# A change to a kernel

A Trainium2 kernel in raw Bass. Each change is traced through the code before it is run; then its result is given, and at the end why.

## The inputs

From the reference program:

~~~python
kernel_name = 'mk_vit_tower_d1_tok_img1024_r4_d0eb12'
~~~

The reference program's inputs, by name, type and shape:

~~~text
x: float32 [8, 3, 256, 256]
L0_tok_scharr: float32 [2, 1, 3, 3]
L0_attn_Wq: float32 [256, 256]
L0_attn_bq: float32 [256]
L0_attn_Wk: float32 [256, 256]
L0_attn_bk: float32 [256]
L0_attn_Wv: float32 [256, 256]
L0_attn_bv: float32 [256]
L0_attn_Wp: float32 [16, 16]
L0_ffn_ln_gamma: float32 [256]
L0_ffn_ln_beta: float32 [256]
L0_ffn_fc1_q: int32 [256, 1024]
L0_ffn_fc1_scales: float32 [2, 1024]
L0_ffn_fc1_bias: float32 [1024]
L0_ffn_fc2_q: int32 [1024, 256]
L0_ffn_fc2_scales: float32 [8, 256]
L0_ffn_fc2_bias: float32 [256]
~~~

## The kernel

This version passes the check below. Parts that the changes do not touch are left out, as marked.

~~~python
import concourse.bass as bass
from concourse import mybir
from contextlib import ExitStack
def vit_tower_kernel(nc, x, scharr, Wq, bq, Wk, bk, Wv, bv, Wp, ln_gamma, ln_beta,
                     fc1_q, fc1_scales, fc1_bias, fc2_q, fc2_scales, fc2_bias, out):
    fp32 = mybir.dt.float32
    fp32r = mybir.dt.float32r
    i32 = mybir.dt.int32
    ALU = mybir.AluOpType
    ACT = mybir.ActivationFunctionType
    AX = mybir.AxisListType
    P = 128
    B, C, N, E = x.shape
    NT = N // P
    KE = E // P
    D = Wp.shape[0]
    HEADS = E // D
    HPT = P // D
    F = fc1_q.shape[1]
    FT = F // P
    PAIRS = B // 2
    COLS = 2 * N
    EPS = 1e-5
    GRAY = (0.2989, 0.587, 0.114)
# ... lines 25 to 30 stand in the diff
    OROWS = 32
    SLOTS = B * UNITS
    AHEAD = 10
    GROUPS = B * 4
# ... lines 35 to 38 left out
    base = (nc.sbuf_base + 63) // 64 * 64
    def at(name, kb, shape, dt):
        size = 4
        for n in shape[1:]:
            size *= n
        assert base + int(kb * KB) + size <= nc.sbuf_usable_end, name
        return nc.alloc_sbuf_tensor_at(name, shape, dt, offset=base + int(kb * KB))
    hid = at("hid", 0, [P, PAIRS, NT, 2, E], fp32)
    ident = at("ident", 16, [P, P], fp32)
    stats = at("stats", 16.5, [P, 4, 6], fp32)
    mv = at("mv", 16.625, [P, 4, 2], fp32)
    rstd = at("rstd", 16.75, [P, 4], fp32)
    mhalf = at("mhalf", 16.8125, [P, 4], fp32)
    vareps = at("vareps", 16.875, [P, 4], fp32)
# ... lines 53 to 58 left out
    qk_bias = at("qk_bias", 17.5, [P, 2, KE], fp32)
    qk_bcol = at("qk_bcol", 17.5625, [P, 2, KE], fp32)
# ... lines 61 to 71 stand in the diff
    picked = at("picked", 18.5625, [P, 4], fp32)
    negrow = at("negrow", 18.75, [NCOL, 2, N], fp32r)
# ... lines 74 to 77 left out
    negsplit = at("negsplit", 24.125, [P, NT, NCOL], fp32)
    vals = at("vals", 25, [P, B, NT, HEADS * VW + 16], fp32)
# ... lines 80 to 89 stand in the diff
    xt_h = at("xt_h", 103.25, [P, KE, COLS], fp32r)
    xt_l = at("xt_l", 107.25, [P, KE, COLS], fp32r)
    qk_h = at("qk_h", 111.25, [P, 4, COLS], fp32r)
    qk_l = at("qk_l", 119.25, [P, 4, COLS], fp32r)
# ... lines 94 to 110 stand in the diff
    probs = at("probs", 43, [P, PBUF, NT * N], fp32)
# ... lines 112 to 128 left out
    qk_dram = nc.dram_tensor("qk_parts", [PAIRS, 2, 2, E, COLS], fp32).ap()
# ... lines 130 to 135 left out
    with ctx:
        def sem(name):
            return ctx.enter_context(nc.semaphore(name))
        bank = [ctx.enter_context(nc.psum_tensor(f"bank{r}", [P, COLS], fp32)) for r in range(8)]
        p2 = bank[3:7]
# ... lines 141 to 147 stand in the diff
        s_x = [sem(f"x_loaded{r}") for r in range(XBUF)]
        s_wraw = sem("ffn_weights_loaded")
        s_small = sem("small_loaded")
        s_masks = sem("masks_ready")
        s_ident = sem("identity_ready")
        s_diag = sem("wp_diagonal_ready")
        s_zero = sem("zeroed")
        s_halom = sem("halo_mask_ready")
# ... lines 156 to 165 stand in the diff
        s_fold = sem("w_folded")
        s_wready = sem("qkv_weights_ready")
        s_dv = sem("vector_chain")
# ... lines 169 to 176 left out
        s_rstd = sem("rstd_ready")
        s_xn = sem("xn_ready")
        s_fill = [sem(f"filled{r}") for r in range(4)]
        s_free = [sem(f"freed{r}") for r in range(4)]
# ... lines 181 to 205 left out
        s_f2 = sem("fc2_done")
# ... lines 207 to 213 stand in the diff
                turns.extend(("tok", p + 1, i) for i in range(2 if p >= 0 else 4))
            if p >= 0:
                if p + 1 < PAIRS:
                    turns.extend(("xt", p, kf) for kf in range(KE))
                    turns.extend(("tok", p + 1, i) for i in (2, 3))
                for i in range(6):
                    turns.append(("qkv", p, i))
                    if (p, i) == XT_LAST:
                        turns.extend(("xt", p + 1, kf) for kf in range(KE))
        turn = {key: n for n, key in enumerate(turns)}
        last_turns = [[key for key in turns if turn[key] % 4 == r][-1] for r in range(4)]
        def turn_bank(key):
            return bank[4 + turn[key] % 4]
        def wait_filled(eng, key):
            n = turn[key]
            eng.wait_ge(s_fill[n % 4], n // 4 + 1)
        def wait_freed(eng, key):
            n = turn[key]
            if n >= 4:
                eng.wait_ge(s_free[n % 4], n // 4)
# ... lines 234 to 236 left out
        def filled(key):
            return s_fill[turn[key] % 4]
        def freed(key):
            return s_free[turn[key] % 4]
# ... lines 241 to 257 left out
        for key in turns:
# ... lines 259 to 277 left out
        ebank, before, held = {}, {}, {}
        wide = max(n for n, key in enumerate(entries) if key[0] == "head") + 1
        for n, key in enumerate(entries):
# ... lines 281 to 296 left out
        def wait_room(eng, *keys):
            used = sorted((before[key] for key in keys if before[key]), key=lambda key: entry[key])
# ... lines 299 to 302 left out
        LN_AT = (SLOTS - 32, SLOTS - 10)
# ... lines 304 to 309 stand in the diff
            def load_x(b):
# ... lines 311 to 313 left out
            def store_qk(p, i):
                op, m = QKV[i]
                wait_read(eng, ("qkv", p, i))
                for part, src in enumerate((qk_h, qk_l)):
                    eng.dma_start(qk_dram[p, op, part, m * P:(m + 1) * P, :], src[:, i, :].bitcast(fp32)).then_inc(s_store[i], 16)
            def load_qk(p, m, k):
                r = p % 2
                op, slot, v = k // 6, k // 2 % 3, k % 2
                part = ((0, 1, 0), (0, 0, 1))[op][slot]
                dst = (qs, ks)[op]
                first = HALF * v + slot
                src = qk_dram[p, op, part, m * P:(m + 1) * P, :].rearrange("(u v d) t -> v d u t", v=2, d=D)[v]
# ... lines 326 to 329 left out
            def load_ffn(layer, part):
                q, sc, tiles = ((fc1_q, fc1_scales, KE), (fc2_q, fc2_scales, FT))[layer]
                lo, hi = (part % 2) * tiles // 2, (part % 2 + 1) * tiles // 2
                n = KE * F // tiles
                if part < 2:
                    src = q.rearrange("(k p) n -> p k n", p=P)[:, lo:hi]
                    eng.dma_start(wraw[:, lo * n:hi * n].rearrange("p (k n) -> p k n", k=hi - lo), src).then_inc(s_wraw, 16)
                else:
                    src = sc[lo:hi].rearrange("(a g) n -> a (g n)", a=1).broadcast_to([P, (hi - lo) * n])
                    eng.dma_start(wscale[:, lo * n:hi * n], src).then_inc(s_wraw, 16)
            eng.dma_start(s_all[:], scharr.rearrange("k o a b -> o (k a b)").broadcast_to([P, 18])).then_inc(s_scharr, 16)
# ... lines 341 to 344 left out
            eng.dma_start(wp_rep[:], Wp.unsqueeze(0).broadcast_to([HPT, D, D])).then_inc(s_wpd, 16)
            for i, src in enumerate((bq, bk)):
# ... lines 347 to 352 stand in the diff
            for dst, src in ((gamma, ln_gamma), (beta, ln_beta), (b1col, fc1_bias)):
                eng.dma_start(dst[:], src.rearrange("(m p) -> p m", p=P), allow_slow_non_contiguous=True).then_inc(s_small, 16)
            eng.dma_start(b2[:], fc2_bias.rearrange("(a n) -> a n", a=1).broadcast_to([P, E])).then_inc(s_small, 16)
            for b in range(4, B):
# ... lines 357 to 364 stand in the diff
                    load_qk(0, m, k)
            for i in range(4):
                store_qk(1, i)
            eng.wait_ge(s_glp, B - 2)
# ... lines 369 to 385 left out
            for s in range(SLOTS):
                for p in (2, 3):
                    first = UNITS * (2 * p - 3) + 4
# ... lines 389 to 410 left out
        def _(eng):
            chain = [0]
            def link(ins):
                chain[0] += 1
                ins.then_inc(s_pl, 1)
                eng.wait_ge(s_pl, chain[0])
            eng.memset(ident[:], 0.0).then_inc(s_zero, 1)
# ... lines 418 to 449 stand in the diff
                                   base=0, pattern=[[-D, HPT], [0, D]], channel_multiplier=1))
            eng.affine_select(out=diag, in_=diag, compare_op=ALU.is_ge, fill=0.0,
                              base=D - 1, pattern=[[D, HPT], [0, D]], channel_multiplier=-1).then_inc(s_diag, 1)
            def gray_low(b):
                p = b // 2
                eng.wait_ge(s_grayh, b + 1)
                if p >= 2:
                    wait_filled(eng, ("tok", p - 2, 3))
                eng.tensor_tensor(gray_l[:, p % 2, :, b % 2, 1:E + 1], gray[:, b % 2],
                                  gray_h[:, p % 2, :, b % 2, 1:E + 1].bitcast(fp32), ALU.subtract).then_inc(s_glp, 1)
# ... lines 460 to 467 stand in the diff
                if u >= 1:
                    wait_entry(eng, ("neg", (u - 1) // 2, (u - 1) % 2))
                src = negmax[:, b % 2, half * 4:(half + 1) * 4].rearrange("p u v t -> p v t u")
                hi, lo = ([negsplit[:, :, HALF * v + 4 * part:HALF * v + 4 * part + 4] for v in range(2)] for part in range(2))
                for v in range(2):
                    ins = eng.tensor_scalar(hi[v].bitcast(fp32r), src[:, v], 1.0, 0.0, ALU.mult, ALU.add)
                link(ins)
                for v in range(2):
                    ins = eng.tensor_tensor(lo[v], src[:, v], hi[v], ALU.subtract)
                ins.then_inc(s_split, 1)
            def add_attention(b, t):
# ... lines 479 to 481 left out
                eng.tensor_tensor(h, h, att[:, u % 2, :], ALU.add).then_inc(s_h2, 1)
# ... lines 483 to 597 left out
        def _(eng):
            chain = [0]
            def link(ins):
                chain[0] += 1
# ... lines 602 to 626 stand in the diff
                eng.wait_ge(s_gray0, b + 1)
                link(eng.scalar_tensor_tensor(out=g, in0=xr[:, b % XBUF, 1], scalar=GRAY[1], in1=g, op0=ALU.mult, op1=ALU.add))
                eng.scalar_tensor_tensor(out=g, in0=xr[:, b % XBUF, 2], scalar=GRAY[2], in1=g, op0=ALU.mult, op1=ALU.add).then_inc(s_gray, 1)
            def gray_low(b):
                p = b // 2
# ... lines 632 to 676 stand in the diff
            def weights(op):
                scale = Q_SCALE if op == 0 else 1.0
                eng.wait_ge(s_fold, op + 1)
                folded = bank[2 + op][:, :].rearrange("p (k n) -> p k n", k=KE)
                cols = slice(op * E, (op + 1) * E)
                link(eng.tensor_scalar(wqk_h[:, :, cols], folded, scale, None, ALU.mult))
                eng.scalar_tensor_tensor(out=wqk_l[:, :, cols], in0=folded, scalar=scale, in1=wqk_h[:, :, cols].bitcast(fp32),
                                         op0=ALU.mult, op1=ALU.subtract).then_inc(s_wready, 1)
                eng.wait_ge(s_fold, 3)
                eng.tensor_scalar(qk_bias[:, op], bank[0][:, KE * op:KE * (op + 1)], scale, None, ALU.mult).then_inc(s_wready, 1)
            def edges(p, t):
                wait_read(eng, ("tok", p, 2 * t))
                wait_read(eng, ("tok", p, 2 * t + 1))
                h = hid[:, p, t].rearrange("p b e -> p (b e)")
                eng.tensor_tensor(h, h, absd[:, t], ALU.add).then_inc(s_edges, 1)
            def moments(src, st, m, done, js=range(4)):
                for j in js:
                    ins = eng.bn_stats(st[:, j, :], src[:, j // 2, j % 2, :])
                link(ins)
                for j in js:
                    ins = eng.bn_aggr(m[:, j, :], st[:, j, :])
                ins.then_inc(done, 1)
# ... lines 699 to 712 stand in the diff
                h, l = norms_of(p)
                eng.tensor_tensor(l[:, kf], turn_bank(key)[:, :], h[:, kf].bitcast(fp32), ALU.subtract).then_inc(freed(key), 1)
            def qkv_out(p, i):
                key = ("qkv", p, i)
                if QKV[i] is None:
                    b = 2 * p + i - 4
                    wait_filled(eng, key)
                    for t in range(NT):
                        dst = vals[:, b, t, 0:HEADS * VW].rearrange("p (h v) -> p h v", v=VW)[:, :, 0:D]
                        src = turn_bank(key)[:, t * E:(t + 1) * E].rearrange("p (h d) -> p h d", d=D)
# ... lines 723 to 725 left out
                    ins.then_inc(freed(key), 1)
# ... lines 727 to 766 left out
            def nt_parts(p, kf):
# ... lines 768 to 778 left out
                eng.tensor_scalar(ntf[:, kf], entry_bank(key)[:, :], gamma[:, kf:kf + 1], beta[:, kf:kf + 1], ALU.mult, ALU.add).then_inc(s_done, 1)
                wait_drained(eng, key)
                link(eng.tensor_copy(nt_h[:, p % 2, kf], ntf[:, kf]))
                eng.tensor_tensor(nt_l[:, p % 2, kf], ntf[:, kf], nt_h[:, p % 2, kf].bitcast(fp32), ALU.subtract).then_inc(s_nt, 1)
            def y_low(n):
                p, f = n // FT, n % FT
                eng.wait_ge(s_silu, n + 1)
                eng.tensor_tensor(y_l[:, p % 2, f], yf[:, n % 2], y_h[:, p % 2, f].bitcast(fp32), ALU.subtract).then_inc(s_y, 1)
            def add_residual(p, j):
# ... lines 788 to 792 left out
                eng.tensor_tensor(osb[:, h, b * E:(b + 1) * E], bank[4 + j][:, 0:E], hid[:, p, h, b, :], ALU.add).then_inc(s_osb, 1)
            edges(0, 0)
# ... lines 795 to 802 stand in the diff
                more = p + 1 < PAIRS
                if more:
                    edges(p + 1, 0)
                if more:
                    for kf in range(KE):
                        xt_low(p, kf)
                    for i in range(2):
                        if ("tok", p + 1, i) in HEAD_AT:
                            largest(HEAD_AT["tok", p + 1, i])
# ... lines 812 to 815 left out
                    tok_moments(p + 1, 1)
# ... lines 817 to 829 stand in the diff
                        for kf in range(KE):
# ... lines 831 to 853 left out
            for j in range(4):
# ... lines 855 to 870 stand in the diff
                    eng.wait_ge(s_glv, b - 1)
                elif b >= 4:
                    eng.wait_ge(s_glp, b - 3)
                eng.activation(gray[:, b % 2], xr[:, b % XBUF, 0], ACT.Copy, scale=GRAY[0]).then_inc(s_gray0, 1)
            def gray_high(b):
                p = b // 2
                eng.wait_ge(s_gray, b + 1)
# ... lines 878 to 897 stand in the diff
                if p == PAIRS - 1:
                    wait_filled(eng, ("tok", p, 3))
                elif p >= 1:
                    wait_filled(eng, ("qkv", p - 1, 5))
                eng.activation(norms_of(p)[0][:, kf], turn_bank(key)[:, :], ACT.Copy).then_inc(s_hi, 1)
            def qk_high(p, i):
# ... lines 904 to 908 left out
                eng.activation(qk_h[:, i], turn_bank(key)[:, :], ACT.Identity, bias=qk_bias[:, op, m:m + 1]).then_inc(s_hi, 1)
            def exp_head(n):
                eng.wait_ge(s_p2, n // 2 + 1)
                if n == 0:
                    eng.wait_ge(s_gray, B)
# ... lines 914 to 916 left out
            def neg_rows(b, half):
                key = ("neg", b, half)
                wait_entry(eng, key)
                if b >= 1:
                    eng.wait_ge(s_p2, UNITS * (b - 1) + 4 * (half + 1))
                eng.activation(negrow[:, half], entry_bank(key)[0:NCOL, 0:N], ACT.Copy).then_inc(s_neg, 1)
            def copy_av(G):
# ... lines 924 to 926 left out
                eng.activation(otr_of(G), av[:, 0:N], ACT.Copy).then_inc(s_ot, 1)
            def silu(n):
                p, f = n // FT, n % FT
                src = bank[F1_BANKS[n % 3]][:, :]
# ... lines 931 to 933 left out
                eng.activation(y_h[:, p % 2, f], src, ACT.Silu, bias=b1col[:, f:f + 1])
                if n >= 2:
# ... lines 936 to 970 stand in the diff
                if p == 0:
                    eng.wait_ge(s_wready, 5)
                if p == PAIRS - 1:
# ... lines 974 to 981 stand in the diff
                exp_head(2 * s + 1)
# ... lines 983 to 986 left out
            eng.activation(unused[:], ident[:, 0:1], ACT.Silu)
# ... lines 988 to 991 left out
        def _(eng):
            def product(dst, pairs, more_after=False, first=True):
                steps = [(l, r) for (lh, ll), (rh, rl) in pairs for l, r in ((lh, rh), (ll, rh), (lh, rl))]
# ... lines 995 to 1020 stand in the diff
            def xt(p, kf):
                key = ("xt", p, kf)
                wait_freed(eng, key)
                if kf == 0:
                    eng.wait_ge(s_xn, NT * (p + 1))
                for b in range(2):
                    for t in range(NT):
                        c = (NT * b + t) * P
                        ins = eng.transpose(turn_bank(key)[:, c:c + P], xn[:, t, b, kf * P:(kf + 1) * P], ident[:])
                ins.then_inc(filled(key), 1)
# ... lines 1031 to 1050 left out
            def scores_by_query(k):
# ... lines 1052 to 1056 left out
                for t in range(NT):
                    for v in range(2):
                        rows = slice(HALF * v, HALF * v + SPLIT)
# ... lines 1060 to 1063 left out
            def scores_by_key(s):
# ... lines 1065 to 1077 left out
                for v in range(2):
                    rows = slice(HALF * v, HALF * v + SPLIT)
                    eng.matmul(p2[(n + v) % 4][:, :].rearrange("p (t n) -> p t n", t=NT), pick[rows, u % 4:u % 4 + 1].broadcast_to([SPLIT, P]),
                               negrow[rows, u // 4].unsqueeze(1).broadcast_to([SPLIT, NT, N]), start=True, stop=False)
                for t in range(NT):
                    for v in range(2):
                        rows = slice(HALF * v, HALF * v + SPLIT)
# ... lines 1085 to 1146 left out
            def fc2(p, f, js=range(4)):
                eng.wait_ge(s_y, FT * p + f + 1)
                if f == 0 and p == 0:
                    eng.wait_ge(s_w2r, 4)
                    eng.wait_ge(s_exp, B * HEADS)
                    eng.wait_ge(s_ot, GROUPS)
                for j in js:
                    if f == 0 and p >= 1:
                        eng.wait_ge(s_osb, 4 * (p - 1) + j + 1)
                    rows = slice(j * P, (j + 1) * P)
                    ins = product(bank[4 + j][:, 0:E], [((y_h[:, p % 2, f, rows], y_l[:, p % 2, f, rows]), (w2_h[:, f], w2_l[:, f]))],
# ... lines 1158 to 1163 stand in the diff
                for m in range(KE):
                    for kf in range(KE):
# ... lines 1166 to 1175 stand in the diff
                for kf in range(KE):
# ... lines 1177 to 1185 left out
            def behind(*key):
                if key in NEG_AT:
                    neg(0, NEG_AT[key])
                if key in HEAD_AT:
                    scores_by_query(HEAD_AT[key])
# ... lines 1191 to 1204 stand in the diff
                    qkv(p, i)
                    behind("qkv", p, i)
                    if (p, i) == XT_LAST:
                        for kf in range(KE):
                            xt(p + 1, kf)
# ... lines 1210 to 1260 left out
~~~

## The check

Each version is built for the chip and then run in the instruction-level simulator with its race detector on. The run must end, and the outputs must be finite and agree with the reference within bounds. A version can fail by a data race, a semaphore race, a deadlock, NaN or inf, wrong values, a read of memory that it has not written, or a refusal by the build. The simulator fills memory that was never written with NaN and refuses most reads of bytes that still belong to an earlier tile.

## Change 1, to the kernel above

~~~diff
--- before.py
+++ after.py
@@ -25,6 +25,7 @@
     Q_SCALE = float(D) ** -0.5
     SPLIT = 3 * D
     HALF = P // 2
+    HROWS = 27
     NCOL = HALF + SPLIT
     UNITS = HEADS // 2
     VW = D + 1
@@ -61,11 +62,6 @@
     gamma = at("gamma", 17.6875, [P, KE], fp32)
     beta = at("beta", 17.75, [P, KE], fp32)
     b1col = at("b1col", 17.8125, [P, FT], fp32)
-    halo_m = at("halo_m", 17.9375, [P, NT, 3], fp32)
-    halo_p = at("halo_p", 18, [P, NT, 2, 3], fp32)
-    halo_w = at("halo_w", 18.0625, [P, NT * 2], fp32)
-    halo_wh = at("halo_wh", 18.125, [P, NT * 2], fp32r)
-    halo_wl = at("halo_wl", 18.1875, [P, NT * 2], fp32)
     s_all = at("s_all", 18.25, [P, 18], fp32)
     unused = at("unused", 18.375, [P, 1], fp32)
     pick = at("pick", 18.5, [P, 4], fp32r)
@@ -80,10 +76,20 @@
     xr = at("xr", 43, [P, XBUF, C, NT, E], fp32)
     gray_h = at("gray_h", 67, [P, 2, NT, 2, E + 2], fp32r)
     gray_l = at("gray_l", 75.125, [P, 2, NT, 2, E + 2], fp32r)
-    band_h = at("band_h", 83.25, [P, 2, 3, P], fp32r)
-    band_l = at("band_l", 86.25, [P, 2, 3, P], fp32r)
-    halo = at("halo", 89.25, [96, B, E], fp32r)
-    halo_b = at("halo_b", 97.25, [96, NT, 2, P], fp32r)
+    band_h = at("band_h", 83.25, [P, 3, 2, HALF], fp32r)
+    band_l = at("band_l", 84.75, [P, 3, 2, HALF], fp32r)
+    halo_m = at("halo_m", 86.25, [HROWS, 3, 3], fp32)
+    halo_p = at("halo_p", 86.3125, [HROWS, 2, 4, 3], fp32)
+    halo_w = at("halo_w", 86.4375, [HROWS, 2, 4], fp32)
+    halo_wh = at("halo_wh", 86.5, [HROWS, 2, 4], fp32r)
+    halo_wl = at("halo_wl", 86.5625, [HROWS, 2, 4], fp32)
+    halo_ws = at("halo_ws", 86.625, [HROWS, 2, 4], fp32)
+    second = at("second", 86.6875, [HROWS, 9], fp32)
+    is_low = at("is_low", 86.75, [HROWS, 1], fp32)
+    is_high = at("is_high", 86.8125, [HROWS, 1], fp32)
+    nmean_a = at("nmean_a", 86.875, [P, 4], fp32)
+    shift_a = at("shift_a", 86.9375, [P, 4], fp32)
+    halo_b = at("halo_b", 97.25, [HROWS, NT, 2, P], fp32r)
     xt2_h = at("xt2_h", 89.25, [P, KE, COLS], fp32r)
     xt2_l = at("xt2_l", 93.25, [P, KE, COLS], fp32r)
     xn = at("xn", 99.25, [P, NT, 2, E], fp32)
@@ -94,17 +100,19 @@
     wqk_h = at("wqk_h", 127.25, [P, KE, 3 * E], fp32r)
     wqk_l = at("wqk_l", 133.25, [P, KE, 3 * E], fp32r)
     bv2 = at("bv2", 139.25, [P, NT, E], fp32)
-    masks = at("masks", 141.25, [P, 3, P], fp32)
+    masks = at("masks", 141.25, [P, 3, HALF], fp32)
     qs = at("qs", 143, [P, 2, UNITS, COLS], fp32r)
     ks = at("ks", 175, [P, 2, UNITS, COLS], fp32r)
-    halo_x = at("halo_x", 143, [32, B, E], fp32)
+    halo_x = at("halo_x", 143, [3 * NT * B, C, E], fp32)
+    halo_g = at("halo_g", 146, [3 * NT * B, E], fp32)
+    halo_h = at("halo_h", 147, [3 * NT * B, E], fp32r)
+    halo_l = at("halo_l", 148, [3 * NT * B, E], fp32r)
+    halo = at("halo", 191, [HROWS, NT, B, E], fp32r)
     wsrc = at("wsrc", 151, [P, 2, KE, E], fp32)
     wtr = at("wtr", 155, [P, 2, KE * E], fp32)
     gray = at("gray", 159, [P, 2, NT, E], fp32)
     absd = at("absd", 163, [P, NT, COLS], fp32)
-    bandp = at("bandp", 163, [P, 2, 3, P], fp32)
-    band = at("band", 167, [P, 3, P], fp32)
-    band1 = at("band1", 173, [P, 3, P], fp32)
+    band = at("band", 167, [P, 3, 2, HALF], fp32)
     wv_src = at("wv_src", 170, [P, KE, E], fp32)
     wp_diag = at("wp_diag", 172, [P, P], fp32)
     wp_rep = at("wp_rep", 172.5, [P, D], fp32)
@@ -141,7 +149,8 @@
         av = bank[7]
         s_scharr = sem("scharr_loaded")
         s_cleared = sem("cleared")
-        s_halo = sem("halo_loaded")
+        s_halo_x = sem("halo_loaded")
+        s_halo = sem("halo_stacked")
         s_wsrc = sem("wq_wk_loaded")
         s_wld = sem("wv_loaded")
         s_wpd = sem("wp_loaded")
@@ -156,10 +165,7 @@
         s_border = sem("gray_borders_zeroed")
         s_pick = sem("pick_ready")
         s_band = sem("band_ready")
-        s_bandp = sem("second_band_parts_ready")
-        s_band1 = sem("second_band_ready")
-        s_halo_h = sem("halo_high_ready")
-        s_halo_l = sem("halo_low_ready")
+        s_halo_g = sem("halo_split")
         s_halo_b = sem("halo_bands_ready")
         s_wt = sem("w_transposed")
         s_wtc = sem("w_transpose_copied")
@@ -207,7 +213,7 @@
         s_osb = sem("out_rows_ready")
         s_out = [sem("out_stored0"), sem("out_stored1")]
         QKV = [(0, 0), (1, 0), (0, 1), (1, 1), None, None]
-        XT_LAST = (PAIRS - 2, 3)
+        XT_LAST = (PAIRS - 2, 4)
         turns = []
         for p in range(-1, PAIRS):
             if p + 1 < PAIRS:
@@ -304,6 +310,12 @@
         F1_BANKS = (2, 1, 3)
         N3_MADE = {FT * (p - 1) + kf: (p, kf) for p in range(1, PAIRS) for kf in range(KE)}
         N3_READ = {n + 2: key for n, key in N3_MADE.items()}
+        def stack_halo(eng, dx):
+            lo, hi = max(0, 1 - dx), E - max(0, dx - 1)
+            for part, src in enumerate((halo_h, halo_h, halo_l)):
+                first = 9 * part + dx
+                eng.dma_start(halo[first:first + 7:3, :, :, lo:hi].rearrange("r t b w -> r (t b) w").bitcast(fp32),
+                              src[:, lo + dx - 1:hi + dx - 1].bitcast(fp32)).then_inc(s_halo, 16)
         block = ctx.enter_context(nc.Block())
         @block.sync
         def _(eng):
@@ -347,6 +359,10 @@
                 eng.dma_start(qk_bcol[:, i, :], src.rearrange("(m p) -> p m", p=P), allow_slow_non_contiguous=True).then_inc(s_wpd, 16)
             load_x(2)
             load_x(3)
+            eng.wait_ge(s_border, 7)
+            eng.wait_ge(s_halo_g, 1)
+            for dx in (1, 2):
+                stack_halo(eng, dx)
             eng.dma_start(wv_src[:], Wv.rearrange("(k p) n -> p k n", p=P)).then_inc(s_wld, 16)
             for t in range(NT):
                 eng.dma_start(bv2[:, t, :], bv.rearrange("(a n) -> a n", a=1).broadcast_to([P, E])).then_inc(s_wld, 16)
@@ -357,8 +373,8 @@
                 load_x(b)
             for i in range(4):
                 store_qk(0, i)
-            eng.wait_ge(s_halo_l, 2)
             eng.wait_ge(s_fold, 3)
+            eng.wait_ge(s_halo, 16 * 9)
             for m in range(KE):
                 stored(0, m)
                 for k in range(12):
@@ -418,32 +434,35 @@
             eng.memset(masks[:], 0.0).then_inc(s_zero, 1)
             eng.wait_ge(s_zero, 2)
             for r in range(3):
-                eng.affine_select(out=masks[:, r], in_=masks[:, r], compare_op=ALU.not_equal, fill=1.0,
-                                  base=1 - r, pattern=[[-1, P]], channel_multiplier=1).then_inc(s_masks, 1)
+                for q in (0, HALF):
+                    half = masks[q:q + HALF, r]
+                    eng.affine_select(out=half, in_=half, compare_op=ALU.not_equal, fill=1.0,
+                                      base=1 - r, pattern=[[-1, HALF]], channel_multiplier=1).then_inc(s_masks, 1)
+            eng.wait_ge(s_masks, 6)
             eng.affine_select(out=ident[:], in_=ident[:], compare_op=ALU.not_equal, fill=1.0,
                               base=0, pattern=[[-1, P]], channel_multiplier=1).then_inc(s_ident, 1)
-            link(eng.memset(halo_m[:], 0.0))
-            for c in range(C):
-                for n, q in enumerate((0, 32, 64)):
-                    rows = halo_m[q:q + 32]
-                    ins = eng.affine_select(out=rows, in_=rows, compare_op=ALU.not_equal, fill=GRAY[c],
-                                            base=-6 * c, pattern=[[-3, NT], [-1, 3]], channel_multiplier=1)
-                    if c < C - 1:
-                        link(ins)
-                    else:
-                        ins.then_inc(s_halom, 1)
-                        eng.wait_ge(s_halom, n + 1)
-            eng.wait_ge(s_scharr, 16)
-            for dy in range(3):
-                for dx in range(3):
-                    w = s_all[:, 9 + 3 * dy + dx:9 + 3 * dy + dx + 1]
-                    dst = bandp[:, dy - 1, dx] if dy else band1[:, dx]
-                    ins = eng.tensor_scalar(dst, masks[:, dy], w, 0.5, ALU.mult, ALU.mult)
-            ins.then_inc(s_bandp, 1)
+            eng.memset(second[:], 0.0).then_inc(s_halom, 1)
+            eng.memset(halo_m[:], 0.0).then_inc(s_halom, 1)
+            eng.wait_ge(s_halom, 2)
+            eng.affine_select(out=second[:], in_=second[:], compare_op=ALU.not_equal, fill=1.0,
+                              base=-9, pattern=[[-1, 9]], channel_multiplier=1).then_inc(s_halom, 1)
+            for part in range(3):
+                eng.affine_select(out=halo_m[:], in_=halo_m[:], compare_op=ALU.not_equal, fill=1.0,
+                                  base=-9 * part, pattern=[[-3, 3], [-1, 3]], channel_multiplier=1).then_inc(s_halom, 1)
+                eng.wait_ge(s_halom, 4 + part)
             link(eng.memset(mhalf[:], -0.5))
             link(eng.memset(negsplit[:], 0.0))
             eng.memset(vals[:, :, :, 0:HEADS * VW].rearrange("p b t (h v) -> p (b t) h v", v=VW)[:, :, :, D:VW], 1.0).then_inc(s_zero, 1)
             eng.memset(vals[:].rearrange("p b t n -> p (b t) n")[:, :, HEADS * VW:], 0.0).then_inc(s_zero, 1)
+            eng.wait_ge(s_halo_x, 16 * 6)
+            eng.tensor_scalar(halo_g[:], halo_x[:, 0], GRAY[0], 0.0, ALU.mult, ALU.add)
+            for c in (1, 2):
+                ins = eng.tensor_scalar(halo_x[:, c], halo_x[:, c], GRAY[c], 0.0, ALU.mult, ALU.add)
+            link(ins)
+            for c in (1, 2):
+                link(eng.tensor_tensor(halo_g[:], halo_g[:], halo_x[:, c], ALU.add))
+            link(eng.tensor_scalar(halo_h[:], halo_g[:], 1.0, 0.0, ALU.mult, ALU.add))
+            eng.tensor_tensor(halo_l[:], halo_g[:], halo_h[:].bitcast(fp32), ALU.subtract).then_inc(s_halo_g, 1)
             eng.wait_ge(s_wpd, 48)
             diag = wp_diag[:].rearrange("p (h e) -> p h e", e=D)
             link(eng.affine_select(out=diag, in_=wp_rep[:].unsqueeze(1).broadcast_to([P, HPT, D]), compare_op=ALU.is_ge, fill=0.0,
@@ -460,8 +479,10 @@
             def tok_rstd(p, t):
                 js = slice(2 * t, 2 * t + 2)
                 eng.wait_ge(s_mv, NT * p + t + 1)
+                eng.tensor_scalar(nmean_a[:, js], mv[:, js, 0], -1.0, 0.0, ALU.mult, ALU.add)
                 link(eng.tensor_scalar(vareps[:, js], mv[:, js, 1], EPS, 1.0, ALU.add, ALU.mult))
-                eng.tensor_tensor(rstd[:, js], vareps[:, js], mhalf[:, js], ALU.pow).then_inc(s_rstd, 1)
+                link(eng.tensor_tensor(rstd[:, js], vareps[:, js], mhalf[:, js], ALU.pow))
+                eng.tensor_tensor(shift_a[:, js], nmean_a[:, js], rstd[:, js], ALU.mult).then_inc(s_rstd, 1)
             def split_max(b, half):
                 u = 2 * b + half
                 wait_drained(eng, ("head", UNITS * b + 4 * half + 3, 1))
@@ -602,25 +623,27 @@
                 ins.then_inc(s_dv, 1)
                 eng.wait_ge(s_dv, chain[0])
             eng.memset(unused[:], 0.0).then_inc(s_cleared, 1)
-            eng.memset(halo_x[:], 0.0).then_inc(s_cleared, 1)
+            for c in (0, E - 1):
+                eng.memset(halo[:].rearrange("p t b e -> p (t b) e")[:, :, c:c + 1].bitcast(fp32), 0.0).then_inc(s_border, 1)
             eng.memset(halo_b[:].bitcast(fp32), 0.0).then_inc(s_border, 1)
             for g in (gray_h, gray_l):
                 for c in (0, E + 1):
                     eng.memset(g[:].rearrange("p a t b e -> p (a t b) e")[:, :, c:c + 1].bitcast(fp32), 0.0).then_inc(s_border, 1)
             eng.wait_ge(s_scharr, 16)
-            eng.wait_ge(s_masks, 3)
+            eng.wait_ge(s_masks, 6)
             for dy in range(3):
-                for dx in range(3):
-                    w = s_all[:, 3 * dy + dx:3 * dy + dx + 1]
-                    if dy == 0:
-                        ins = eng.tensor_scalar(band[:, dx], masks[:, dy], w, None, ALU.mult)
-                    else:
-                        ins = eng.scalar_tensor_tensor(out=band[:, dx], in0=masks[:, dy], scalar=w,
-                                                       in1=band[:, dx], op0=ALU.mult, op1=ALU.add)
+                for k in range(2):
+                    for dx in range(3):
+                        w = s_all[:, 9 * k + 3 * dy + dx:9 * k + 3 * dy + dx + 1]
+                        if dy == 0:
+                            ins = eng.tensor_scalar(band[:, dx, k], masks[:, dy], w, None, ALU.mult)
+                        else:
+                            ins = eng.scalar_tensor_tensor(out=band[:, dx, k], in0=masks[:, dy], scalar=w,
+                                                           in1=band[:, dx, k], op0=ALU.mult, op1=ALU.add)
                 link(ins)
-            link(eng.tensor_scalar(band_h[:, 0], band[:], 0.5, None, ALU.mult))
-            eng.scalar_tensor_tensor(out=band_l[:, 0].rearrange("p d j -> p (d j)"), in0=band[:].rearrange("p d j -> p (d j)"),
-                                     scalar=0.5, in1=band_h[:, 0].rearrange("p d j -> p (d j)").bitcast(fp32),
+            flat = [t[:].rearrange("p d k j -> p (d k j)") for t in (band, band_h, band_l)]
+            link(eng.tensor_scalar(flat[1], flat[0], 0.5, None, ALU.mult))
+            eng.scalar_tensor_tensor(out=flat[2], in0=flat[0], scalar=0.5, in1=flat[1].bitcast(fp32),
                                      op0=ALU.mult, op1=ALU.subtract).then_inc(s_band, 1)
             def gray_add(b):
                 g = gray[:, b % 2]
@@ -632,45 +655,42 @@
                 eng.wait_ge(s_grayh, b + 1)
                 eng.tensor_tensor(gray_l[:, p % 2, :, b % 2, 1:E + 1], gray[:, b % 2],
                                   gray_h[:, p % 2, :, b % 2, 1:E + 1].bitcast(fp32), ALU.subtract).then_inc(s_glv, 1)
-            def halo_low(bs, n):
-                eng.wait_ge(s_halo_h, 2 * n)
-                eng.tensor_tensor(halo[64:96, bs], halo_x[:, bs], halo[0:32, bs].bitcast(fp32), ALU.subtract).then_inc(s_halo_l, 1)
-            eng.wait_ge(s_halom, 3)
-            for t in range(NT):
-                dy = 2 if t == 0 else 0
-                ins = eng.tensor_tensor(halo_p[:, t], halo_m[:, t].unsqueeze(1).broadcast_to([P, 2, 3]),
-                                        s_all[:].rearrange("p (k a) -> p k a", k=2)[:, :, 3 * dy:3 * dy + 3], ALU.mult)
-            link(ins)
-            link(eng.tensor_reduce(halo_w[:], halo_p[:].rearrange("p t k x -> p (t k) x"), AX.X, ALU.add))
-            link(eng.tensor_scalar(halo_wh[:], halo_w[:], 0.5, None, ALU.mult))
-            link(eng.scalar_tensor_tensor(out=halo_wl[:], in0=halo_w[:], scalar=0.5, in1=halo_wh[:].bitcast(fp32),
-                                          op0=ALU.mult, op1=ALU.subtract))
-            eng.wait_ge(s_border, 1)
-            eng.wait_ge(s_dv, chain[0])
-            for t in range(NT):
-                edge = P - 1 if t == 0 else 0
-                ins = eng.tensor_copy(halo_b[:, t, :, edge], halo_wh[0:96, 2 * t:2 * t + 2].bitcast(fp32))
-            link(ins)
-            for t in range(NT):
-                edge = P - 1 if t == 0 else 0
-                ins = eng.tensor_copy(halo_b[32:64, t, :, edge], halo_wl[32:64, 2 * t:2 * t + 2])
-            ins.then_inc(s_halo_b, 1)
-            eng.wait_ge(s_ident, 1)
-            link(eng.tensor_reduce(picked[:], ident[:].rearrange("p (v c r u) -> p u v c r", v=2, c=8, r=2)[:, :, :, 0], AX.XY, ALU.add))
-            eng.tensor_copy(pick[:], picked[:]).then_inc(s_pick, 1)
+            def halo_bands():
+                eng.wait_ge(s_halom, 6)
+                for i, (r, dy) in enumerate(((1, 2), (0, 0), (2, 2), (2, 0))):
+                    ins = eng.tensor_tensor(halo_p[:, :, i], halo_m[:, r].unsqueeze(1).broadcast_to([HROWS, 2, 3]),
+                                            s_all[0:HROWS].rearrange("p (k a) -> p k a", k=2)[:, :, 3 * dy:3 * dy + 3], ALU.mult)
+                link(ins)
+                link(eng.tensor_reduce(halo_w[:], halo_p[:], AX.X, ALU.add))
+                link(eng.tensor_scalar(halo_wh[:], halo_w[:], 0.5, None, ALU.mult))
+                link(eng.scalar_tensor_tensor(out=halo_wl[:], in0=halo_w[:], scalar=0.5, in1=halo_wh[:].bitcast(fp32),
+                                              op0=ALU.mult, op1=ALU.subtract))
+                link(eng.tensor_reduce(is_low[:], second[:], AX.X, ALU.add))
+                link(eng.tensor_scalar(is_high[:], is_low[:], -1.0, 1.0, ALU.mult, ALU.add))
+                link(eng.tensor_scalar(halo_wl[:], halo_wl[:], is_low[:, 0:1], None, ALU.mult))
+                link(eng.scalar_tensor_tensor(out=halo_ws[:], in0=halo_wh[:].bitcast(fp32), scalar=is_high[:, 0:1],
+                                              in1=halo_wl[:], op0=ALU.mult, op1=ALU.add))
+                eng.wait_ge(s_border, 3)
+                for half, col in enumerate((HALF - 1, 0)):
+                    for k in range(2):
+                        for t in range(NT):
+                            dst = halo_b[:, t, half, HALF * k + col:HALF * k + col + 1]
+                            eng.tensor_copy(dst, halo_ws[:, k, half:half + 1])
+                for t in range(NT):
+                    for k in range(2):
+                        col = HALF * k + (HALF - 1) * (1 - t)
+                        ins = eng.tensor_copy(halo_b[:, t, 1 - t, col:col + 1], halo_ws[:, k, 2 + t:3 + t])
+                ins.then_inc(s_halo_b, 1)
             gray_add(0)
             gray_add(1)
             gray_low(0)
             gray_low(1)
-            eng.wait_ge(s_bandp, 1)
-            for i in range(2):
-                link(eng.tensor_tensor(band1[:], band1[:], bandp[:, i], ALU.add))
-            link(eng.tensor_copy(band_h[:, 1], band1[:]))
-            eng.tensor_tensor(band_l[:, 1], band1[:], band_h[:, 1].bitcast(fp32), ALU.subtract).then_inc(s_band1, 1)
-            halo_low(slice(0, 2), 1)
+            halo_bands()
             gray_add(2)
             gray_add(3)
-            halo_low(slice(2, B), 2)
+            eng.wait_ge(s_ident, 1)
+            link(eng.tensor_reduce(picked[:], ident[:].rearrange("p (v c r u) -> p u v c r", v=2, c=8, r=2)[:, :, :, 0], AX.XY, ALU.add))
+            eng.tensor_copy(pick[:], picked[:]).then_inc(s_pick, 1)
             eng.wait_ge(s_wld, 16 * (NT + 1))
             link(eng.tensor_copy(wqk_h[:, :, 2 * E:], wv_src[:]))
             eng.tensor_tensor(wqk_l[:, :, 2 * E:], wv_src[:], wqk_h[:, :, 2 * E:].bitcast(fp32), ALU.subtract).then_inc(s_wready, 1)
@@ -699,14 +719,6 @@
             def tok_moments(p, t):
                 eng.wait_ge(s_edges, NT * p + t + 1)
                 moments(hid[:, p], stats, mv, s_mv, (2 * t, 2 * t + 1))
-            def tok_normalise(p, t):
-                eng.wait_ge(s_rstd, NT * p + t + 1)
-                if p >= 1 and t == 0:
-                    wait_filled(eng, ("xt", p - 1, KE - 1))
-                for j in (2 * t, 2 * t + 1):
-                    ins = eng.tensor_scalar(xn[:, j // 2, j % 2, :], hid[:, p, j // 2, j % 2, :], mv[:, j, 0:1], rstd[:, j:j + 1],
-                                            ALU.subtract, ALU.mult)
-                ins.then_inc(s_xn, 1)
             def xt_low(p, kf):
                 key = ("xt", p, kf)
                 eng.wait_ge(s_hi, 6 * p + kf + 1)
@@ -795,8 +807,6 @@
             tok_moments(0, 0)
             edges(0, 1)
             tok_moments(0, 1)
-            tok_normalise(0, 0)
-            tok_normalise(0, 1)
             for op in range(2):
                 weights(op)
             for p in range(PAIRS):
@@ -817,13 +827,10 @@
                     for i in (2, 3):
                         if ("tok", p + 1, i) in HEAD_AT:
                             largest(HEAD_AT["tok", p + 1, i])
-                    tok_normalise(p + 1, 0)
                 for i in range(6):
                     qkv_out(p, i)
                     if i == 0 and p + 2 < PAIRS:
                         gray_add(2 * p + 5)
-                    if i == 0 and more:
-                        tok_normalise(p + 1, 1)
                     if ("qkv", p, i) in HEAD_AT:
                         largest(HEAD_AT["qkv", p, i])
                     if (p, i) == XT_LAST:
@@ -855,16 +862,12 @@
                 add_residual(PAIRS - 1, j)
         @block.scalar
         def _(eng):
+            for t in range(NT):
+                for r, row in enumerate((t * P + HALF - 1, t * P + HALF, P - t)):
+                    first = B * (NT * r + t)
+                    eng.dma_start(halo_x[first:first + B], x[:, :, row, :]).then_inc(s_halo_x, 16)
             eng.wait_ge(s_cleared, 1)
             eng.activation(unused[:], unused[:], ACT.Copy)
-            eng.wait_ge(s_cleared, 2)
-            for t in range(NT):
-                row = P if t == 0 else P - 1
-                for dx in range(3):
-                    lo, hi = max(0, 1 - dx), E - max(0, dx - 1)
-                    first = 3 * t + dx
-                    eng.dma_start(halo_x[first:first + 6 * C - 5:6, :, lo:hi],
-                                  x[:, :, row, lo + dx - 1:hi + dx - 1].rearrange("b c w -> c b w")).then_inc(s_halo, 16)
             def gray_scale(b):
                 eng.wait_ge(s_x[b % XBUF], 16 * (b // XBUF + 1))
                 if 2 <= b < 4:
@@ -878,20 +881,23 @@
                 if p >= 2:
                     wait_filled(eng, ("tok", p - 2, 3))
                 eng.activation(gray_h[:, p % 2, :, b % 2, 1:E + 1], gray[:, b % 2], ACT.Copy).then_inc(s_grayh, 1)
-            def halo_high(bs):
-                for q in (0, 32):
-                    eng.activation(halo[q:q + 32, bs], halo_x[:, bs], ACT.Copy).then_inc(s_halo_h, 1)
-            def edge(p, i):
-                key = ("tok", p, i)
-                t = i // 2
-                wait_filled(eng, key)
-                if i % 2 == 0:
-                    if p >= 1:
+            def edge(p, t):
+                for half in range(2):
+                    key = ("tok", p, 2 * t + half)
+                    rows = slice(HALF * half, HALF * (half + 1))
+                    wait_filled(eng, key)
+                    eng.activation(hid[rows, p, t].rearrange("p b e -> p (b e)"), turn_bank(key)[0:HALF, :], ACT.Abs)
+                    if p >= 1 and half == 0:
                         eng.wait_ge(s_edges, NT * (p - 1) + t + 1)
-                    dst = absd[:, t]
-                else:
-                    dst = hid[:, p, t].rearrange("p b e -> p (b e)")
-                eng.activation(dst, turn_bank(key)[:, :], ACT.Abs).then_inc(freed(key), 1)
+                    eng.activation(absd[rows, t], turn_bank(key)[HALF:P, :], ACT.Abs).then_inc(freed(key), 1)
+            def tok_normalise(p, t):
+                eng.wait_ge(s_rstd, NT * p + t + 1)
+                if p >= 1 and t == 0:
+                    wait_filled(eng, ("xt", p - 1, KE - 1))
+                for j in (2 * t, 2 * t + 1):
+                    ins = eng.activation(xn[:, j // 2, j % 2, :], hid[:, p, j // 2, j % 2, :], ACT.Identity, scale=rstd[:, j:j + 1],
+                                         bias=shift_a[:, j:j + 1])
+                ins.then_inc(s_xn, 1)
             def xt_high(p, kf):
                 key = ("xt", p, kf)
                 wait_filled(eng, key)
@@ -936,35 +942,33 @@
                     eng.wait_ge(s_y, n - 1)
                 eng.activation(yf[:, n % 2], src, ACT.Silu, bias=b1col[:, f:f + 1]).then_inc(s_silu, 1)
             gray_scale(0)
+            gray_high(0)
             gray_scale(1)
-            gray_high(0)
             gray_high(1)
-            eng.wait_ge(s_halo, 16 * 3 * NT)
-            halo_high(slice(0, 2))
+            eng.wait_ge(s_border, 7)
+            eng.wait_ge(s_halo_g, 1)
+            stack_halo(eng, 0)
+            gray_scale(2)
+            gray_scale(3)
+            edge(0, 0)
+            gray_high(2)
+            gray_high(3)
+            edge(0, 1)
             for op in range(2):
                 eng.wait_ge(s_wt, op + 1)
                 eng.activation(wtr[:, op], bank[op][:, :], ACT.Copy).then_inc(s_wtc, 1)
-            gray_scale(2)
-            gray_scale(3)
-            halo_high(slice(2, B))
-            eng.wait_ge(s_band1, 1)
-            edge(0, 0)
-            gray_high(2)
-            gray_high(3)
-            for i in range(1, 4):
-                edge(0, i)
+            for t in range(NT):
+                tok_normalise(0, t)
             for p in range(PAIRS):
                 more = p + 1 < PAIRS
                 if more:
                     edge(p + 1, 0)
-                    edge(p + 1, 1)
                 for kf in range(KE):
                     xt_high(p, kf)
                 if p + 2 < PAIRS:
                     gray_scale(2 * p + 4)
                 if more:
-                    edge(p + 1, 2)
-                    edge(p + 1, 3)
+                    edge(p + 1, 1)
                 if p + 2 < PAIRS:
                     gray_high(2 * p + 4)
                     gray_scale(2 * p + 5)
@@ -974,8 +978,12 @@
                     neg_rows(0, 0)
                 for i in range(4):
                     qk_high(p, i)
+                    if i == 1 and more:
+                        tok_normalise(p + 1, 0)
                     if i == 1 and p + 2 < PAIRS:
                         gray_high(2 * p + 5)
+                if more:
+                    tok_normalise(p + 1, 1)
             neg_rows(0, 1)
             for s in range(SLOTS):
                 exp_head(2 * s)
@@ -995,26 +1003,33 @@
                 for i, (l, r) in enumerate(steps):
                     ins = eng.matmul(dst, l, r, start=first and i == 0, stop=i == len(steps) - 1 and not more_after)
                 return ins
-            def tok(p, i):
-                t, k = i // 2, i % 2
-                key = ("tok", p, i)
-                wait_freed(eng, key)
-                if p == 0 and i == 1:
-                    eng.wait_ge(s_band1, 1)
-                if i == 0:
+            def tok(p, t):
+                keys = [("tok", p, 2 * t + half) for half in range(2)]
+                for key in keys:
+                    wait_freed(eng, key)
+                if t == 0:
                     if p == 0:
                         eng.wait_ge(s_glv, 2)
                     else:
                         eng.wait_ge(s_glp, 2 * p)
-                dst = turn_bank(key)[:, :].rearrange("p (b e) -> p b e", b=2)
-                product(dst, [((band_h[:, k, dx], band_l[:, k, dx]),
-                               (gray_h[:, p % 2, t, :, dx:dx + E], gray_l[:, p % 2, t, :, dx:dx + E])) for dx in range(3)], more_after=True)
-                if p == 0 and i == 0:
+                dst = [turn_bank(key)[:, :].rearrange("p (b e) -> p b e", b=2) for key in keys]
+                for dx in range(3):
+                    for i, (w, g) in enumerate(((band_h, gray_h), (band_l, gray_h), (band_h, gray_l))):
+                        for half in range(2):
+                            rows = slice(HALF * half, HALF * (half + 1))
+                            eng.matmul(dst[half], w[rows, dx].rearrange("p k j -> p (k j)"), g[rows, p % 2, t, :, dx:dx + E],
+                                       start=dx == 0 and i == 0, stop=False)
+                if p == 0:
+                    return
+                tok_halo(p, t)
+            def tok_halo(p, t):
+                if p == 0 and t == 0:
                     eng.wait_ge(s_halo_b, 1)
-                    eng.wait_ge(s_halo_l, 1)
-                if p == 1 and i == 0:
-                    eng.wait_ge(s_halo_l, 2)
-                eng.matmul(dst, halo_b[:, t, k], halo[:, 2 * p:2 * p + 2, :], start=False, stop=True).then_inc(filled(key), 1)
+                    eng.wait_ge(s_halo, 16 * 9)
+                for half in range(2):
+                    key = ("tok", p, 2 * t + half)
+                    eng.matmul(turn_bank(key)[:, :].rearrange("p (b e) -> p b e", b=2), halo_b[:, t, half], halo[:, t, 2 * p:2 * p + 2],
+                               start=False, stop=True).then_inc(filled(key), 1)
             def keep_busy(n):
                 for i in range(n):
                     eng.transpose(bank[7][:, 0:P], ident[:], ident[:])
@@ -1158,6 +1173,10 @@
                                   more_after=f < FT - 1, first=f == 0)
                     if f == FT - 1:
                         ins.then_inc(s_f2, 1)
+            eng.wait_ge(s_band, 1)
+            eng.wait_ge(s_border, 4)
+            for t in range(NT):
+                tok(0, t)
             eng.wait_ge(s_ident, 1)
             eng.wait_ge(s_wsrc, 32)
             for op in range(2):
@@ -1166,10 +1185,8 @@
                         c = (m * KE + kf) * P
                         ins = eng.transpose(bank[op][:, c:c + P], wsrc[:, op, kf, m * P:(m + 1) * P], ident[:])
                 ins.then_inc(s_wt, 1)
-            eng.wait_ge(s_band, 1)
-            eng.wait_ge(s_border, 4)
-            for i in range(4):
-                tok(0, i)
+            for t in range(NT):
+                tok_halo(0, t)
             eng.wait_ge(s_diag, 1)
             for op in range(2):
                 eng.wait_ge(s_wtc, op + 1)
@@ -1191,14 +1208,12 @@
             for p in range(PAIRS):
                 more = p + 1 < PAIRS
                 if more:
-                    for i in range(2):
-                        tok(p + 1, i)
-                        behind("tok", p + 1, i)
+                    tok(p + 1, 0)
+                    behind("tok", p + 1, 1)
                     for kf in range(KE):
                         xt(p, kf)
-                    for i in (2, 3):
-                        tok(p + 1, i)
-                        behind("tok", p + 1, i)
+                    tok(p + 1, 1)
+                    behind("tok", p + 1, 3)
                 if p == 0:
                     eng.wait_ge(s_wready, 5)
                 for i in range(6):
~~~

### Trace

1. Hunks, in order.
 - HROWS=27 is added. The old halo tiles at 17.94–18.25 go.
 - band_h/band_l shrink to [P,3,2,64]. Small halo tiles plus nmean_a/shift_a sit at 86.25–87. halo_b becomes 27 rows.
 - halo_x/g/h/l take 143–149, halo takes 191, and bandp/band1 go.
 - Semaphores s_halo_x and s_halo_g appear, and s_halo now counts the stacking. XT_LAST becomes (PAIRS-2, 4).
 - stack_halo is called from sync (dx 1, 2) and scalar (dx 0).
 - Pool: half masks, second/halo_m, halo gray split, shift_a.
 - Vector: border memsets, band, halo_bands; normalise removed.
 - Scalar: row loads, per-half edge, tok_normalise, new order.
 - Tensor: half-row tok, separate tok_halo, prologue reorder, `behind` only for i = 1 and 3.

2. Sizes. vals (25 to 43) and qs (32 KiB) fit E=256, D=16, HEADS=16, UNITS=8, B=8, PAIRS=4, COLS=512. band_h is 1536 B: 83.25 to 84.75; band_l ends at 86.25. halo_m is 36 B in 64, halo_p 96 B in 128, halo_w 32 B in 64. halo_x is 3 KiB (143–146), then 1 KiB each to 149; wsrc starts at 151. halo is 2·8·256·4 = 16 KiB, 191–207, ending exactly where ks ends. No new top is reached.

3. Pool counts. Six mask selects give s_masks 6, which vector and Pool both await. s_halom: two memsets (2), second (3), then halo_m parts 4, 5, 6, matching `4 + part` and vector's 6. s_halo_x: 2·3 DMAs = 96, equal to `16 * 6`. s_halo: three calls of three DMAs = 144, the only value awaited, so two issuing queues cannot meet a partial wait.

4. Border counts. Vector increments twice for halo, once for halo_b (3), and four times for gray (7). stack_halo's issuers wait 7; halo_bands waits 3. Does the tensor wait of 4 leave gray_l's edge columns uncovered? `eng.wait_ge(s_band, 1)` comes first, and that increment follows all seven memsets and linked operations on vector's strict FIFO. Covered.

5. Halo contents. Rows loaded for t=0: 63, 64, 128; for t=1: 191, 192, 127, at partition 8(2r+t)+b. stack_halo writes rows 9·part+dx+3r, [3,16,w], from [48,w]. Partitions come from dim 0 on both sides, as the Trainium skill's DMA page requires. Unequal shapes with equal counts already occur in `wp_rep[:]` from [HPT, D, D]. dx=0 writes columns 1..255 from 0..254; dx=2 writes 0..254 from 1..255; the missing columns are the memset ones. No NaN is left in 27 rows.

6. Weights. halo_m[p,r,dx]=1 at p=9part+3r+dx. second marks rows 9..17, the low-weight, high-data part; the other parts carry high weights with h or l. Index 0 = (r1, dy2) goes to half 0 column 63, which needs row tP+64. Index 1 = (r0, dy0) goes to half 1 column 0, which needs tP+63. Index 2 goes to t=0, half 1, column 63 (row 128); index 3 to t=1, half 0, column 0 (row 127). All match. Both band and halo carry the 0.5; gray factors are now applied in halo_g.

7. Band orientation. Masks set j = i+1-r in each half, so output j takes row j+dy-1. Columns k·64+j put k=0 in PSUM partitions 0–63 and k=1 in 64–127. `edge` sends 0:64 to hid[rows] and 64:128 to absd[rows]; starts 0 and 64. The values agree with edges' sum.

8. PSUM. Half 0 and half 1 use separate banks, each opened by its own start at dx=0, i=0. For pair 0 the groups in banks 4–7 stay open while transposes use banks 0 and 1; no start touches 4–7. The Trainium skill's PSUM page warns of different row tiles in one bank. The halo product on rows 0–26 enters half 1's bank after products on rows 64–127. No collision is likely, since the two differ in rows, 27 against 64, and the collision measured on that page is of row tiles of one tiling mode.

9. Startup deadlock? Scalar: gray_high(0) needs gray_add(0), which needs gray_scale(0) and stands on vector behind the waits for s_scharr 16 and s_masks 6. The chain progresses.

10. Steady state. Could scalar tok_normalise(1,0), placed before gray_high(5), block Pool? The old vector code waited s_rstd 3 before gray_add(5), so Pool's tok_rstd(1,0) precedes its gray_low(5). tok_normalise(1,1) stands after gray_high(5), as its old place required. No cycle.

11. Lost waits. Vector no longer waits on s_rstd before overwriting mv. moments(p+1,0) follows edges(p+1,0), which waits on scalar's edge(p+1,0), which is queued after tok_normalise(p,1) and its s_rstd wait. The same chain protects rstd and shift_a. xn reuse keeps the xt(p-1, KE-1) wait. nmean_a is written before vareps, and the link on a later elementwise Pool operation covers it on the same cores.

12. XT_LAST. Turns become qkv(2,4), xt(3,0), xt(3,1), qkv(2,5). xt(3) needs s_xn 8 from scalar after qk_high(2,3), filled earlier. xt_low(3,0) needs s_hi 19, scalar's first product of pair 3. `turns`, vector and tensor read the one constant, so their orders match.

13. Reuse of 143–149: sync waits 144 before load_qk(0), so stacking reads are finished. Reuse of 191–207 by ks[:,1]: loads of pair 1 are in lines left out. They also overwrite absd (163–167) through qs[:,1], which edges(3,1) reads after tok(3) fills, so an adequate wait there would cover halo; the line is not printed.

14. `behind("tok", p + 1, 0)` and 2 vanish, while vector still tests all i. HEAD_AT is left out; an even entry would hang, but none is shown. Tiles over 86.875 are also left out.

15. Forecast: printed counts, indices and orders close. The riskiest new access is halo at 191 under ks[:,1], with HEAD_AT next. For pair 0, `eng.wait_ge(s_halo, 16 * 9)` closes the read of halo. A pass is expected, with the remaining doubt in the unprinted lines.

Verdict before the run: it passes the check (chance of passing: 73 in 100).

### Result

The version passed the check.

## Why change 1 passed

A near version failed with a data race:

~~~text
RaceCondition: Serialization hazard (Pool instruction with Q7 core 0 reading SBUF partitions 64-79 then Pool instruction with Q7 core 4 reading SBUF partitions 64-79): the earlier instruction is Pool instruction #13 and engine Pool is only synchronized with Pool instructions through #6 when the current instruction issues; two Q7 cores both reading, or both writing, the same 16 SBUF partitions at the same time can corrupt data and hang the Pool engine (seen on trn2 hardware). Make the Pool engine wait for the earlier instruction's completion before it issues the current one.
Earlier instruction:
[cut]
~~~

From that version to this one:

~~~diff
--- before.py
+++ after.py
@@ -439,4 +439,5 @@
                     eng.affine_select(out=half, in_=half, compare_op=ALU.not_equal, fill=1.0,
                                       base=1 - r, pattern=[[-1, HALF]], channel_multiplier=1).then_inc(s_masks, 1)
+            eng.wait_ge(s_masks, 6)
             eng.affine_select(out=ident[:], in_=ident[:], compare_op=ALU.not_equal, fill=1.0,
                               base=0, pattern=[[-1, P]], channel_multiplier=1).then_inc(s_ident, 1)
~~~

The weakest place is the Pool setup. The mask selects now run on two halves, `half = masks[q:q + HALF, r]` with `q` 0 or 64. The message fits Q7 cores counted from the operand's start partition, so in a select starting at 64, core 0 handles 64–79. The next instruction, the select on `ident[:]`, starts at 0 over 128 partitions, so core 4 handles 64–79. The tiles differ, but two cores would read the same SBUF partitions. The Trainium skill's GPSIMD page states that consecutive Pool instructions are no barrier between cores.

The near version differs only by lacking `eng.wait_ge(s_masks, 6)` before that select. Its message names core 0, then core 4, both reading 64–79, with Pool synchronized only through #6. The earlier instruction's text is cut, so pairing #13 with a `q = 64` mask select is likely rather than printed.

The wait needs all six increments (three `r`, two halves), so every half select is complete first. Inside the loop each half uses only cores 0–3, and each core meets 0–63 and 64–127 in its own order, so no two cores share partitions. The full-width `masks` memset before the loop is closed by `eng.wait_ge(s_zero, 2)`.

On a chip. No chip run of this version is shown, and a pass in the simulator leaves that open.

The trace in hindsight. The forecast was right, but the trace never met the hazard that the near version shows. Step 3 came closest: it counted "Six mask selects give s_masks 6, which vector and Pool both await", yet did not ask why Pool awaits it or which cores serve a start of 64. Step 11 used "on the same cores" only for `nmean_a`. Steps 13 and 14 rested on left-out lines: the pair 1 loads over `halo`, the entries of `HEAD_AT`, and tiles over 86.875. The pass settles those doubts for the simulator only. Step 15 named `halo` under `ks[:,1]` as the riskiest access, leaving the Pool wait unweighed.

To carry over. When a full-width Pool instruction is split into pieces with a nonzero start partition, map the Q7 cores from each start and check for a completion wait between a piece and any neighbouring Pool instruction whose different cores touch the same partitions, even in another tile.
